# A change to a kernel

A Trainium2 kernel in raw Bass. Each change is traced through the code before it is run; then its result is given, and at the end why.

## The inputs

From the reference program:

~~~python
kernel_name = 'mk_decoder_preln_d2_seqx_r4_e046d4'
~~~

The reference program's inputs, by name, type and shape:

~~~text
x: float32 [4, 512, 512]
ctx_1024: float32 [4, 512, 256]
L0_attn_wq: float32 [2048, 512]
L0_attn_wk: float32 [512, 512]
L0_attn_wv: float32 [512, 512]
L0_attn_wo: float32 [512, 2048]
L0_xattn_Wq: float32 [128, 256]
L0_xattn_bq: float32 [128]
L0_xattn_Wk: float32 [128, 256]
L0_xattn_bk: float32 [128]
L0_ffn_lut: float32 [16]
L0_ffn_gate_idx: int32 [1376, 512]
L0_ffn_up_idx: int32 [1376, 512]
L0_ffn_down_idx: int32 [512, 1376]
L1_attn_W_attn: float32 [512, 1536]
L1_attn_W_proj: float32 [512, 512]
L1_attn_lambda_q1: float32 [512]
L1_attn_lambda_k1: float32 [512]
L1_attn_lambda_q2: float32 [512]
L1_attn_lambda_k2: float32 [512]
L1_xattn_in_proj_w: float32 [512, 256]
L1_xattn_conv_w: float32 [512, 4]
L1_xattn_conv_b: float32 [512]
L1_xattn_x_proj_w: float32 [48, 512]
L1_xattn_dt_proj_w: float32 [512, 16]
L1_xattn_dt_proj_b: float32 [512]
L1_xattn_A_log: float32 [512, 16]
L1_xattn_D: float32 [512]
L1_ffn_factors: float32 [8, 512, 512]
L1_ffn_bias: float32 [512]
~~~

## The kernel

This version passes the check below. Parts that the changes do not touch are left out, as marked.

~~~python
import math
from contextlib import ExitStack
import numpy as np
import concourse.bass as bass
from concourse import mybir
ALU = mybir.AluOpType
ACT = mybir.ActivationFunctionType
AX_X = mybir.AxisListType.X
F32 = mybir.dt.float32
F32R = mybir.dt.float32r
BF16 = mybir.dt.bfloat16
I32 = mybir.dt.int32
P = 128
B, T, D = 4, 512, 512
TT = T // P
# ... lines 16 to 18 left out
EPS = 1e-5
# ... lines 20 to 27 left out
DH, DHD = 16, 16
LAMBDA_INIT = 0.8 - 0.6 * math.exp(-0.3 * 0)
DI, DS, DC, DR = 512, 16, 4, 16
ET = DI // P
# ... lines 32 to 38 left out
class Ring:
    def __init__(self, full, free, steps, last_steps=None):
        self.full, self.free = full, free
        self.place, self.per = self.deal(steps)
        self.last_place = self.place if last_steps is None else self.deal(last_steps)[0]
# ... lines 44 to 56 left out
    def wait_free(self, eng, i, out=None, consumed=()):
# ... lines 58 to 64 left out
        for b, count in need.items():
            eng.wait_ge(self.free[b], i * self.per[b] + count + 1)
class Core:
    def __init__(self, nc):
        self.nc, self.taken = nc, []
    def sem(self, name):
        self.taken.append(self.nc.alloc_semaphore(name=name))
        return self.taken[-1]
    def sems(self, name, n):
        return [self.sem(f"{name}{k}") for k in range(n)]
    def clear(self):
        self.nc.clear_and_free_semaphores(self.taken)
        self.taken = []
        self.nc.all_engine_barrier()
class Consts:
    def __init__(self, sb):
        self.ident = sb("ident", [P, P], F32)
        self.ident_bf = sb("ident_bf", [P, P], BF16)
# ... lines 83 to 88 stand in the diff
        self.waited = core.sem(f"{tag}_ln_waited")
        self.var_ready = core.sem(f"{tag}_ln_var")
        self.rstd_ready = core.sem(f"{tag}_ln_rstd")
        self.xn_ready = core.sem(f"{tag}_ln_xn")
        self.stats = sb(f"{tag}_stats", [P, TT, 6], F32)
        self.mean_var = sb(f"{tag}_mean_var", [P, TT, 2], F32)
        self.var_eps = sb(f"{tag}_var_eps", [P, TT], F32)
        self.rstd = sb(f"{tag}_rstd", [P, TT], F32)
        self.xn = sb(f"{tag}_xn", [P, TT, D], F32)
def start_at_one(eng, *sems):
    for sem in sems:
        eng.sem_inc(sem, 1)
def wait_apart(eng, sem, value, waited):
    eng.wait_ge(sem, value)
    eng.sem_inc(waited, 1)
# ... lines 104 to 107 left out
def norm_stats(nc, dve, norm, x, i):
    for tt in range(TT):
        last = nc.vector.bn_stats(norm.stats[:, tt, :], x[:, i, tt, :])
    last.then_inc(norm.stats_done, 1)
    wait_apart(dve, norm.stats_done, i * 2 + 1, norm.waited)
    for tt in range(TT):
        last = nc.vector.bn_aggr(norm.mean_var[:, tt, :], norm.stats[:, tt, :])
    last.then_inc(norm.stats_done, 1)
    dve.wait_ge(norm.stats_done, i * 2 + 2)
    nc.vector.tensor_scalar(norm.var_eps[:], norm.mean_var[:, :, 1], EPS, None, ALU.add) \
        .then_inc(norm.var_ready, 1)
def norm_apply(nc, dve, norm, x, i):
    dve.wait_ge(norm.rstd_ready, i + 1)
# ... lines 121 to 126 stand in the diff
    norm_apply(nc, dve, norm, x, i)
def norm_gpsimd(nc, pool, norm, minus_half, i):
    pool.wait_ge(norm.var_ready, i + 1)
    nc.gpsimd.tensor_tensor(norm.rstd[:], norm.var_eps[:], minus_half[:], ALU.pow) \
        .then_inc(norm.rstd_ready, 1)
def norm_tensor(nc, pe, norm, ident, ring, banks, i, in_pass=None, tiles=range(KD)):
    pe.wait_ge(norm.xn_ready, (i + 1) * TT)
    for k in tiles:
        b, turn = ring.at(("xn", k), i if in_pass is None else in_pass)
        pe.wait_ge(ring.free[b], turn)
        for tt in range(TT):
            mm = nc.tensor.transpose(banks[b][:, tt * P:(tt + 1) * P],
                                     norm.xn[:, tt, k * P:(k + 1) * P], ident[:])
        mm.then_inc(ring.full[b], 1)
def stage_setup(core, sb, dram, x, consts):
# ... lines 142 to 144 left out
    with nc.Block() as block:
# ... lines 146 to 152 left out
        def _(dve):
            nc.vector.memset(consts.minus_half[:], -0.5)
# ... lines 155 to 158 left out
class Lookup:
    PER_PASS = CHUNKS // B
    STEPS = 5
    def __init__(self, core, sb, dram, scratch):
        self.nc, self.dram, self.scratch = core.nc, dram, scratch
        self.lut = sb("f_lut", [P, LUT], I32)
        self.lut_xor = sb("f_lut_xor", [P, LUT // 2], I32)
        self.idx = sb("f_idx", [P, 2, CH], I32)
        self.mask = sb("f_mask", [P, 4, CH], I32)
        self.picks = sb("f_picks", [P, LUT // 2, CH], I32)
        self.lut_in = core.sem("f_lut_in")
        self.lut_ready = core.sem("f_lut_ready")
        self.waited = core.sem("f_waited")
        self.idx_in = core.sems("f_idx_in", 2)
        self.step_done = core.sem("f_step")
        self.stored = core.sem("f_stored")
# ... lines 175 to 206 left out
    def pick(self, i, n):
# ... lines 208 to 212 left out
        for bit in range(1, 4):
            last = dve.tensor_scalar(mask[:, bit, :], self.idx[:, s, :], 1 << bit, None, ALU.bitwise_and)
        last.then_inc(self.step_done, 1)
        self.own_step(i, n, 1)
        for j in reversed(range(LUT // 2)):
            if j == 0:
                dve.wait_ge(self.stored, (i * self.PER_PASS + n) * 16 + 1)
            last = dve.tensor_scalar(picks[:, j, :], mask[:, 0, :], self.lut_xor[:, j:j + 1],
                                     self.lut[:, 2 * j:2 * j + 1], ALU.bitwise_and, ALU.bitwise_xor)
        last.then_inc(self.step_done, 1)
    def choose(self, i, n):
        for level in range(3):
            self.own_step(i, n, 2 + level)
            half = 1 << level
            for j in range(0, LUT // 2, 2 * half):
                last = self.nc.vector.copy_predicated(self.picks[:, j, :], self.mask[:, level + 1, :],
                                                      self.picks[:, j + half, :])
            last.then_inc(self.step_done, 1)
def stage_window_attention(core, sb, psum, dram, x, consts, scratch):
# ... lines 232 to 239 left out
    norm = Norm(core, sb, "a")
# ... lines 241 to 270 left out
    first = Ring(core.sems("a_first_full", 4), core.sems("a_first_free", 4), xn_steps + proj(0) + v_steps)
# ... lines 272 to 293 left out
    with nc.Block() as block:
# ... lines 295 to 306 left out
        def _(pe):
# ... lines 308 to 345 left out
            def weigh(i, g, tt):
                ring.wait_free(pe, i, ("pv", g, tt),
                               consumed=[("turn", g, tt, prev) for prev in range(min(tt, 1) + 1)])
                b, _ = ring.at(("pv", g, tt), i)
                for prev in range(min(tt, 1) + 1):
                    mm = nc.tensor.matmul(banks[b][:], v[:, tt - prev, g * HD:(g + 1) * HD],
                                          prob_t[:, tt % 2, prev, :],
                                          start=(prev == 0), stop=(prev == min(tt, 1)))
                mm.then_inc(ring.full[b], 1)
# ... lines 355 to 405 left out
        def _(act):
# ... lines 407 to 428 left out
            def features(ring, i):
                for k in (1, 3):
                    take(("xn", k), i, xn_t[:, k, :], ring)
# ... lines 432 to 469 left out
        def _(dve):
# ... lines 471 to 490 left out
            def features(ring, i):
                for k in (0, 2):
                    take(("xn", k), i, xn_t[:, k, :], ring)
# ... lines 494 to 540 left out
        def _(pool):
            def rope_sums(ring, in_pass, i, g, steps):
                for step in steps:
# ... lines 544 to 547 left out
                    nc.gpsimd.tensor_tensor(rope_b[:, s, :], rope_b[:, s, :], sin2[:], ALU.mult).then_inc(by_sin, 1)
# ... lines 549 to 577 left out
class WeightSplit:
    PER_PASS = 4
    SW = W_DOWN // (B * PER_PASS)
    def __init__(self, core, sb, scratch):
        self.nc, self.scratch = core.nc, scratch
        self.raw = sb("w_raw", [P, 2, self.SW], F32)
        self.hi = sb("w_hi", [P, 2, self.SW], F32R)
        self.lo = sb("w_lo", [P, 2, self.SW], F32R)
        self.raw_in = core.sems("w_raw_in", 2)
        self.rounded = core.sems("w_rounded", 2)
        self.subtracted = core.sems("w_subtracted", 2)
        self.stored = core.sems("w_stored", 2)
# ... lines 590 to 593 left out
    def load(self, sp, i, n):
        if n >= 2:
            sp.wait_ge(self.subtracted[n % 2], self.turn(i, n))
        sp.dma_start(self.raw[:, n % 2, :].bitcast(I32), self.scratch["weights"][:, self.columns(i, n)]) \
# ... lines 598 to 602 left out
    def subtract(self, pool, i, n):
        pool.wait_ge(self.rounded[n % 2], self.turn(i, n) + 1)
        self.nc.gpsimd.tensor_tensor(self.lo[:, n % 2, :], self.raw[:, n % 2, :], self.hi[:, n % 2, :].bitcast(F32),
                                     ALU.subtract).then_inc(self.subtracted[n % 2], 1)
    def store(self, sp, i, n):
        sp.wait_ge(self.subtracted[n % 2], self.turn(i, n) + 1)
        for name, tile in (("weights_hi", self.hi), ("weights_lo", self.lo)):
            sp.dma_start(self.scratch[name][:, self.columns(i, n)], tile[:, n % 2, :].bitcast(F32)) \
                .then_inc(self.stored[n % 2], 16)
# ... lines 612 to 618 stand in the diff
    w_rest_in = core.sem("b_in_w_rest")
    stored = core.sem("b_stored")
    STORES = 4 * 16
# ... lines 622 to 626 left out
    norm = Norm(core, sb, "b")
# ... lines 628 to 637 left out
    banks = [psum(f"b_bank{b}", [P, 512], F32) for b in range(NB)]
    xn_steps = [("xn", k) for k in range(KD)]
# ... lines 640 to 662 left out
    m_banks = [psum(f"m_bank{b}", [P, 512], F32) for b in range(4)]
# ... lines 664 to 679 left out
    factor_sum = sb("r_factor_sum", [P, KD, D], F32)
    factor_in = core.sems("r_factor_in", 2)
    factor_added = core.sem("r_factor_added")
# ... lines 683 to 688 stand in the diff
            ctx = dram["ctx_t"].rearrange("b (k p) t -> p b k t", p=P)
            sp.dma_start(ctx_t[:, 0], ctx[:, 0]).then_inc(w_in, 16)
            sp.dma_start(wq[:], dram["x_wq_t"].rearrange("(k p) o -> p k o", p=P)).then_inc(w_in, 16)
# ... lines 692 to 699 left out
            with sp.Fori(0, B) as i:
# ... lines 701 to 708 left out
                sp.dma_start(scratch["bc"][i], dbl[DR:DR + 2 * DS, :]).then_inc(stored, 16)
# ... lines 710 to 712 left out
                for ready, count, name, tile in ((d_u_ready, (i + 1) * ET, "y", d_u),
                                                 (delta_ready, (i + 1) * ET, "delta", delta),
                                                 (products, (i + 1) * ET + 1, "delta_u", delta_u)):
                    sp.wait_ge(ready, count)
                    sp.dma_start(scratch[name][i], tile[:]).then_inc(stored, 16)
# ... lines 718 to 720 left out
            sp.dma_start(scratch["factor_sum"], factor_sum[:]).then_inc(stored, 16)
# ... lines 722 to 724 left out
        def _(pe):
# ... lines 726 to 734 left out
            def weigh(i, tt):
                ring.wait_free(pe, i, ("out", tt), consumed=xn_steps + turn_steps if tt == 0 else ())
                b, _ = ring.at(("out", tt), i)
                for n in range(TT):
                    mm = nc.tensor.matmul(banks[b][:], xn_t[:, n, tt * P:(tt + 1) * P], att_t[:, n, :],
                                          start=(n == 0), stop=(n == TT - 1))
                mm.then_inc(ring.full[b], 1)
# ... lines 742 to 843 left out
        def _(dve):
            def add(i, tts):
# ... lines 846 to 853 left out
            def one_pass(i, more):
                for m in range(TT):
# ... lines 856 to 859 left out
                    nc.vector.tensor_scalar(neg_m[:, m:m + 1], mx[:, m:m + 1], -1.0, None, ALU.mult) \
# ... lines 861 to 867 left out
                for tap in range(1, DC):
                    for et in range(ET):
# ... lines 870 to 873 left out
                        nc.vector.scalar_tensor_tensor(
                            out=conv[:, et, :], in0=padded[:, et, tap:tap + T], scalar=cols[:, et, tap:tap + 1],
                            in1=conv[:, et, :], op0=ALU.mult, op1=ALU.add).then_inc(conv_step, 1)
                add(i, (0, 1, 2))
# ... lines 878 to 881 left out
                add(i, (3,))
                for et in range(ET):
                    b, turn = m_ring.at(("dt", et), i)
                    dve.wait_ge(m_ring.free[b], turn + 1)
                    nc.vector.scalar_tensor_tensor(out=e[:, et, :], in0=dt[:, et, :], scalar=-1.0, in1=dt[:, et, :],
# ... lines 887 to 892 stand in the diff
                                                   op0=ALU.subtract, op1=ALU.subtract).then_inc(log_step, 1)
                for et in range(ET):
                    dve.wait_ge(log_step, i * (2 * ET) + et + 1)
                    nc.vector.tensor_tensor(log1p[:, et, :], log1p[:, et, :], e[:, et, :], ALU.subtract) \
                        .then_inc(log_step, 1)
                for et in range(ET):
                    dve.wait_ge(log_step, i * (2 * ET) + ET + et + 1)
                    nc.vector.scalar_tensor_tensor(out=delta[:, et, :], in0=dt[:, et, :], scalar=0.0,
                                                   in1=log1p[:, et, :], op0=ALU.max, op1=ALU.add) \
# ... lines 902 to 904 left out
        def _(pool):
            def one_pass(i, more):
                for m in range(TT):
                    wait_apart(pool, rsum_ready, i * TT + m + 1, waited)
                    nc.gpsimd.tensor_scalar(att[:, m, :], att[:, m, :], rsum[:, m:m + 1], 1.0,
                                            ALU.mult, ALU.mult).then_inc(att_ready, 1)
                for s in range(2):
                    pool.wait_ge(factor_in[s], i * 16 + 16)
                    pool.wait_ge(factor_added, i * PER_PASS + s + 1)
                    nc.gpsimd.tensor_tensor(factor_sum[:], factor_sum[:], factor[:, s], ALU.add) \
                        .then_inc(factor_added, 1)
                split.subtract(pool, i, 0)
                split.subtract(pool, i, 1)
                wait_apart(pool, stored, i * STORES + 1, waited)
                for et in range(ET):
                    wait_apart(pool, u_ready, i * ET + et + 2, waited)
                    nc.gpsimd.tensor_scalar(d_u[:, et, :], u[:, et, :], cols[:, et, DC + 2:DC + 3], 1.0,
                                            ALU.mult, ALU.mult).then_inc(d_u_ready, 1)
                for et in range(ET):
                    wait_apart(pool, e_ready, i * ET + et + 1, waited)
                    nc.gpsimd.tensor_scalar(one_e[:, et, :], e[:, et, :], 1.0, 1.0, ALU.mult, ALU.add) \
# ... lines 926 to 931 stand in the diff
                        .then_inc(products, 1)
                split.subtract(pool, i, 2)
                split.subtract(pool, i, 3)
            norm_gpsimd(nc, pool, norm, consts.minus_half, 0)
# ... lines 936 to 938 left out
class Scan:
    N = 16 * 2 * B
    GROUPS = N // 4
    SLOTS = 5
    ROWS = 3
    def __init__(self, core, sb, psum, dram, scratch, consts):
        self.nc, self.dram, self.scratch, self.consts = core.nc, dram, scratch, consts
        self.a = sb("s_a", [P, ET, DS], F32)
        self.delta = sb("s_delta", [P, 2, 2, T], F32)
        self.delta_u = sb("s_delta_u", [P, 2, 2, T], F32)
        self.y = sb("s_y", [P, 2, T], F32)
        self.b_rows = sb("s_b_rows", [P, self.ROWS, 2, T], F32)
        self.c_parts = sb("s_c_parts", [P, T], F32R)
        self.c_raw = sb("s_c_raw", [P, T], F32)
        self.c_hi = sb("s_c_hi", [P, T], F32R)
        self.pick_raw = sb("s_pick_raw", [P, B * DS + 1], F32)
        self.c_pick = sb("s_c_pick", [P, B * DS], F32R)
        self.state = sb("s_state", [P, self.SLOTS, 2, T], F32)
        self.group = sb("s_group", [P, 2, 2, T], F32)
        self.decay = [psum(f"s_decay{k}", [P, T], F32) for k in range(2)]
        self.c_bank = [psum(f"s_c{k}", [P, T], F32) for k in range(2)]
        self.y_bank = [psum(f"s_y{k}", [P, T], F32) for k in range(2)]
        self.a_in = core.sem("s_a_in")
        self.a_step = core.sem("s_a_step")
        self.pick_in = core.sem("s_pick_in")
        self.delta_in = core.sems("s_delta_in", 2)
        self.delta_u_in = core.sems("s_delta_u_in", 2)
        self.y_in = core.sem("s_y_in")
        self.b_in = core.sems("s_b_in", self.ROWS)
        self.c_in = core.sem("s_c_in")
        self.picked = core.sem("s_picked")
        self.c_rounded = core.sem("s_c_rounded")
        self.c_split = core.sem("s_c_split")
        self.stored = core.sem("s_stored")
        self.decayed = core.sem("s_decayed")
        self.fed = core.sem("s_fed")
        self.scanned = core.sem("s_scanned")
        self.c_spread = core.sem("s_c_spread")
        self.weighed = core.sem("s_weighed")
        self.gathered = core.sem("s_gathered")
        self.summed = core.sem("s_summed")
        self.y_taken = core.sem("s_y_taken")
# ... lines 981 to 986 stand in the diff
    def load_half(self, sp, h):
        i, own, s = h // 2, slice(h % 2 * 2, h % 2 * 2 + 2), h % 2
        if h >= 2:
            sp.wait_ge(self.decayed, 32 * (h - 1))
        sp.dma_start(self.delta[:, s], self.scratch["delta"][i, :, own, :]).then_inc(self.delta_in[s], 16)
        if h >= 2:
            sp.wait_ge(self.fed, 16 * (h - 1))
        sp.dma_start(self.delta_u[:, s], self.scratch["delta_u"][i, :, own, :]).then_inc(self.delta_u_in[s], 16)
    def load_rows(self, sp, r):
# ... lines 996 to 998 left out
        sp.dma_start(self.b_rows[:, s], self.scratch["bc"][i, n:n + 2, :].rearrange("(o n) t -> o n t", o=1)
                     .broadcast_to([P, 2, T])).then_inc(self.b_in[s], 16)
    def load_y(self, sp, h):
        if h:
            sp.wait_ge(self.stored, h * 16)
        sp.dma_start(self.y[:], self.scratch["y"][h // 2, :, h % 2 * 2:h % 2 * 2 + 2, :]).then_inc(self.y_in, 16)
    def store_half(self, sp, h):
        sp.wait_ge(self.y_taken, 2 * h + 2)
        sp.dma_start(self.scratch["y"][h // 2, :, h % 2 * 2:h % 2 * 2 + 2, :], self.y[:]) \
            .then_inc(self.stored, 16)
    def sync(self, sp):
        self.load_half(sp, 0)
# ... lines 1011 to 1016 stand in the diff
                    self.load_y(sp, h)
                    if h + 1 < 2 * B:
# ... lines 1019 to 1049 left out
    def scalar_setup(self, act):
        act.wait_ge(self.a_in, 16)
        self.nc.scalar.activation(self.a[:], self.a[:], ACT.Exp).then_inc(self.a_step, 1)
        act.wait_ge(self.pick_in, 16)
        self.nc.scalar.copy(self.c_pick[:], self.pick_raw[:, 0:B * DS]).then_inc(self.picked, 1)
        act.wait_ge(self.c_in, P // DS * 16)
        self.nc.scalar.copy(self.c_hi[:], self.c_raw[:]).then_inc(self.c_rounded, 1)
        act.wait_ge(self.a_step, 2)
# ... lines 1058 to 1095 left out
    def gpsimd(self, pool, c):
        if c >= 2:
            self.gather(pool, c - 2)
        if c + 2 < self.N:
            self.feed(pool, c + 2)
# ... lines 1101 to 1103 left out
    def vector_setup(self, dve):
        dve.wait_ge(self.a_step, 1)
        self.nc.vector.tensor_scalar(self.a[:], self.a[:], -1.0, None, ALU.mult).then_inc(self.a_step, 1)
        dve.wait_ge(self.pick_in, 16)
        dve.wait_ge(self.c_rounded, 1)
        dve.scalar_tensor_tensor(out=self.c_parts[:], in0=self.c_hi[:].bitcast(F32),
                                 scalar=self.pick_raw[:, B * DS:B * DS + 1], in1=self.c_raw[:],
                                 op0=ALU.mult, op1=ALU.add).then_inc(self.c_split, 1)
    def scan(self, dve, c, e):
        u, s = 2 * c + e, c % self.SLOTS
# ... lines 1114 to 1116 left out
        dve.tensor_tensor_scan(self.state[:, s, e, :], self.decay[u % 2][:], self.state[:, s, e, :],
                               0.0, ALU.mult, ALU.add).then_inc(self.scanned, 1)
    def weigh(self, dve, c):
        s = c % self.SLOTS
        dve.wait_ge(self.scanned, 2 * c + 2)
        dve.wait_ge(self.c_spread, c + 1)
        row = self.c_bank[c % 2][:].rearrange("p (o t) -> p o t", o=1)
        dve.tensor_tensor(self.state[:, s], self.state[:, s], row.broadcast_to([P, 2, T]), ALU.mult) \
            .then_inc(self.weighed, 1)
    def take_y(self, dve, h):
        dve.wait_ge(self.y_in, (h + 1) * 16)
        dve.wait_ge(self.summed, 4 * h + 4)
        for e in range(2):
            dve.tensor_tensor(self.y[:, e, :], self.y_bank[e][:], self.y[:, e, :], ALU.add) \
                .then_inc(self.y_taken, 1)
    def vector(self, dve, c):
        self.scan(dve, c, 0)
        if c:
            self.weigh(dve, c - 1)
# ... lines 1136 to 1145 stand in the diff
    w_down = sb("c_w_down", [P, OT, D], F32)
    norm = Norm(core, sb, "c")
    xn_parts = sb("c_xn_parts", [P, 2, KD, T], F32R)
# ... lines 1149 to 1154 stand in the diff
    w_down_in = core.sem("c_w_down_in")
    xn_rounded = core.sem("c_xn_rounded")
    width = [min(P, INTER - o * P) for o in range(OT)]
# ... lines 1158 to 1174 left out
    def load_weights(eng, i, o):
        n = i * OT + o
        s, columns = n % SLOTS, slice(o * 2 * KD * P, o * 2 * KD * P + 2 * KD * width[o])
        for part, name in enumerate(("weights_hi", "weights_lo")):
            eng.dma_start(w_parts[:, s, part, 0:2 * KD * width[o]].bitcast(F32), scratch[name][:, columns]) \
                .then_inc(w_in[s], 16)
# ... lines 1181 to 1188 stand in the diff
        def _(pe):
            def wait_free(b, turn):
                if turn:
                    pe.wait_ge(free[b], turn)
            def features(i):
                pe.wait_ge(norm.xn_ready, (i + 1) * TT)
                for k in range(KD):
                    wait_free(k % 2, xn_turn(i, k))
                    for tt in range(TT):
                        mm = nc.tensor.transpose(banks[k % 2][:, tt * P:(tt + 1) * P],
                                                 norm.xn[:, tt, k * P:(k + 1) * P], consts.ident[:])
                    mm.then_inc(full[k % 2], 1)
            def fill(i, j):
# ... lines 1202 to 1206 left out
                if b == 0:
                    pe.wait_ge(w_in[n % SLOTS], (n // SLOTS + 1) * 32)
                wait_free(b, fill_turn(i, o))
                terms = [(k, w, x_) for k in range(KD) for w, x_ in ((0, 0), (0, 1), (1, 0))]
                for k, w, x_ in terms:
                    at = (b * KD + k) * width[o]
                    mm = nc.tensor.matmul(banks[b][0:width[o], :], w_parts[:, n % SLOTS, w, at:at + width[o]],
# ... lines 1214 to 1229 left out
            for i in range(B):
                for j in range(PIECES):
                    if j < FILLS:
                        fill(i, j)
                    elif j == XN_AT:
                        if i + 1 < B:
                            features(i + 1)
                    else:
                        down(i, *down_piece(j))
                    if i == 0 and j == 0:
                        scan.tensor_setup(pe)
                    for c in chunks[j]:
                        scan.tensor(pe, 32 * i + c)
            scan.tensor_end(pe)
        @block.scalar
        def _(act):
            def features(i):
                for k in range(KD):
                    act.wait_ge(full[k % 2], xn_turn(i, k) + 1)
                    nc.scalar.copy(xn_parts[:, 0, k, :], banks[k % 2][:]).then_inc(xn_rounded, 1)
# ... lines 1250 to 1253 left out
            def load_ahead(n):
                if n < B * OT:
                    if n >= SLOTS:
# ... lines 1257 to 1266 stand in the diff
                for j in range(PIECES):
                    for c in chunks[j]:
                        scan.scalar(act, 32 * i + c)
                    if j < FILLS and j % 2 == 1:
                        gate(i, j // 2)
                        if i * OT + j // 2 >= 1:
                            load_ahead(i * OT + j // 2 + SLOTS - 1)
                    if j == XN_AT and i + 1 < B:
                        features(i + 1)
        @block.vector
        def _(dve):
            def features(i):
                for k in range(KD):
                    dve.wait_ge(xn_rounded, i * KD + k + 1)
                    nc.vector.tensor_tensor(xn_parts[:, 1, k, :], banks[k % 2][:], xn_parts[:, 0, k, :].bitcast(F32),
                                            ALU.subtract).then_inc(free[k % 2], 1)
            def lift(i, o):
                dve.wait_ge(free[0], fill_turn(i, o) + 1)
                dve.wait_ge(full[1], fill_turn(i, o) + 1)
                nc.vector.tensor_tensor(h_t[0:width[o], o, :], banks[1][0:width[o], :],
                                        h_t[0:width[o], o, :], ALU.mult).then_inc(free[1], 1)
            def add(i, tt):
# ... lines 1289 to 1298 stand in the diff
                        lift(i, j // 2 - 1)
                    if j > FILLS and j != XN_AT + 1 and (j == XN_AT or down_piece(j)[1] == 0):
                        add(i, 1 if j == XN_AT else down_piece(j)[0] - 1)
                    if i + 1 < B and j == STATS_AT:
                        norm_stats(nc, dve, norm, x, i + 1)
                    if i + 1 < B and j == NORM_AT:
                        norm_apply(nc, dve, norm, x, i + 1)
                    for c in chunks[j]:
                        scan.vector(dve, 32 * i + c)
# ... lines 1308 to 1317 stand in the diff
                    if i + 1 < B and j == STATS_AT + 1:
                        norm_gpsimd(nc, pool, norm, consts.minus_half, i + 1)
# ... lines 1320 to 1326 stand in the diff
    GROUPS = DH // HG
    VD = D // DH
# ... lines 1329 to 1334 left out
    norm = Norm(core, sb, "d")
# ... lines 1336 to 1339 left out
    ks = sb("d_ks", [P, DH, T], F32R)
# ... lines 1341 to 1346 left out
    banks = [psum(f"d_bank{b}", [P, 512], F32) for b in range(4)]
    score = [psum(f"d_score{s}", [P, T], F32) for s in range(2)]
    acc = psum("d_acc", [P, T], F32)
    acc_sum = psum("d_acc_sum", [P, T], F32)
    ROWS = HG * TT
    ROWS_AT = ((0, 2), (2, 7), (7, 11), (11, 16))
    xn_steps = [("xn", k) for k in range(KD)]
# ... lines 1354 to 1368 left out
    first = Ring(core.sems("d_first_full", 4), core.sems("d_first_free", 4),
                 xn_steps + [("q", 0), ("k", 0), ("q", 1), ("k", 1)] + v_steps
                 + rows_steps(0, 0, ROWS) + [("neg", 0)])
# ... lines 1372 to 1380 left out
    exp_done = core.sems("d_exp_done", 2)
    acc_full = core.sem("d_acc_full")
# ... lines 1383 to 1388 stand in the diff
        def _(sp):
            for n, name in enumerate(("lq1", "lk1", "lq2", "lk2")):
# ... lines 1391 to 1398 left out
            def stack(ring, in_pass, g):
                for n, (rows, parts) in enumerate(((qs, (hi, lo, hi)), (ks, (hi, hi, lo)))):
                    b, turn = ring.at(("qk"[n], g), in_pass)
                    sp.wait_ge(ring.free[b], turn + 1)
                    for block_, part in enumerate(parts):
                        for j in range(HG):
                            sp.dma_start(rows[block_ * E2:(block_ + 1) * E2, g * HG + j, :].bitcast(F32),
                                         part[j * E2:(j + 1) * E2, n, :].bitcast(F32)) \
# ... lines 1407 to 1415 left out
        def _(pe):
# ... lines 1417 to 1446 left out
            def columns(n, g, st, half):
                if st == 0 and half == 0:
                    pe.wait_ge(max_in, n * 16 + 16)
                for s in range(2):
                    h = g * HG + 2 * half + s
                    pe.wait_ge(exp_done[s], n * FILLS + st * 2 + half + 1)
                    nc.tensor.matmul(score[s][:], ks[0:3 * E2 + 1, h, st * P:(st + 1) * P],
                                     qs[0:3 * E2 + 1, h, :], start=True, stop=True).then_inc(score_full[s], 1)
            def weigh(n, g, st, half):
                if half == 0:
                    if st == 0:
                        pe.wait_ge(acc_free, n + 1)
                    for s in range(2):
                        pe.wait_ge(exp_done[s], n * FILLS + st * 2 + 2 + 1)
                for j in range(HG):
                    h = g * HG + j
                    out = (acc_sum if half else acc)[j * VD:(j + 1) * VD, :]
                    left = consts.ones[:, 0:VD] if half else v[:, st, h * VD:(h + 1) * VD]
                    mm = nc.tensor.matmul(out, left, prob_t[:, st % 2, j, :], start=(st == 0), stop=(st == TT - 1))
                if half:
                    mm.then_inc(prob_used if st < TT - 1 else acc_full, 1)
# ... lines 1468 to 1522 left out
                values(first, 0, tt)
            for m in range(2):
# ... lines 1525 to 1530 stand in the diff
        @block.scalar
        def _(act):
            def features(ring, in_pass):
                for k in (1, 3):
                    b, turn = ring.at(("xn", k), in_pass)
                    act.wait_ge(ring.full[b], turn)
                    nc.scalar.copy(xn_t[:, k, :], banks[b][:]).then_inc(ring.free[b], 1)
# ... lines 1538 to 1560 left out
            def one_pass(i, more):
                for g in range(GROUPS):
# ... lines 1563 to 1573 left out
                    if g == 1 and more:
                        features(ring, i)
                    if g + 1 < GROUPS:
                        exponentials(n + 1, 0, 0)
                if more:
# ... lines 1579 to 1588 stand in the diff
                    high(first, 0, g, kind, g)
            for tt in (1, 3):
                values(first, 0, tt)
# ... lines 1592 to 1594 left out
        def _(dve):
            def features(ring, in_pass):
                for k in (0, 2):
                    b, turn = ring.at(("xn", k), in_pass)
                    dve.wait_ge(ring.full[b], turn)
                    nc.vector.tensor_copy(xn_t[:, k, :], banks[b][:]).then_inc(ring.free[b], 1)
# ... lines 1601 to 1605 left out
            def low(ring, in_pass, n, kind, g):
# ... lines 1607 to 1610 left out
                if m == 0:
                    ins = nc.vector.scalar_tensor_tensor(
                        out=lo[:, m, :], in0=banks[b][:], scalar=coef[:], in1=hi[:, m, :].bitcast(F32),
                        op0=ALU.mult, op1=ALU.subtract)
# ... lines 1615 to 1624 left out
            def negated(ring, in_pass, n, g):
# ... lines 1626 to 1629 left out
                nc.vector.tensor_scalar(neg_t[:], banks[b][0:HG * TT, 0:P], -1.0, None, ALU.mult) \
                    .then_inc(ring.free[b], 1)
            def finish(n, g):
# ... lines 1633 to 1635 left out
                nc.vector.scalar_tensor_tensor(out=out_t[:, g, :], in0=acc[:], scalar=1.0 - LAMBDA_INIT,
                                               in1=rsum[:], op0=ALU.mult, op1=ALU.mult).then_inc(acc_free, 1)
            def one_pass(i, more):
                for g in range(GROUPS):
# ... lines 1640 to 1649 left out
                    if rows_on:
                        negated(ring, i, n + 1, rg)
                    if g == 0 and more:
# ... lines 1653 to 1658 stand in the diff
                for tt in range(TT):
                    b, turn = ring.at(("out", tt), i)
# ... lines 1661 to 1668 stand in the diff
                red = nc.vector.tensor_tensor_reduce(lam_v[:, 2 * n, :], lam_v[:, 2 * n, :], lam_v[:, 2 * n + 1, :],
                                                     1.0, 0.0, ALU.mult, ALU.add, lam_s[:, n:n + 1])
            red.then_inc(lam_step, 1)
            dve.wait_ge(lam_step, 3)
            nc.vector.tensor_tensor(lam_s[:, 4:5], lam_s[:, 2:3], lam_s[:, 3:4], ALU.subtract) \
                .then_inc(lam_step, 1)
            dve.wait_ge(lam_step, 4)
            nc.vector.tensor_scalar(lam_s[:, 5:6], lam_s[:, 4:5], LAMBDA_INIT, rowsel[:, 1:2], ALU.add, ALU.mult) \
                .then_inc(lam_step, 1)
            dve.wait_ge(lam_step, 5)
            nc.vector.tensor_tensor(coef[:], rowsel[:, 0:1], lam_s[:, 5:6], ALU.subtract).then_inc(lam_step, 1)
# ... lines 1680 to 1688 left out
        def _(pool):
            def store_maxima(ring, in_pass, g):
                b, turn = ring.at(("neg", g), in_pass)
                wait_apart(pool, ring.free[b], turn + 1, waited)
                pool.dma_start(qs[3 * E2:3 * E2 + 1, g * HG:(g + 1) * HG, :]
                               .rearrange("o j (t c) -> o (j t) c", c=P).bitcast(F32),
                               neg_t[:].bitcast(F32)).then_inc(max_in, 16)
            def one_pass(i, more):
                for g in range(GROUPS):
                    if more or g + 1 < GROUPS:
# ... lines 1699 to 1708 stand in the diff
    z = sb("g_z", [P, ET, T], F32)
    gy = sb("g_gy", [P, ET, T], F32)
    y_in = core.sems("g_y_in", B)
    silu_done = core.sem("g_silu")
    gated = core.sem("g_gated")
    norm = Norm(core, sb, "r")
# ... lines 1715 to 1721 left out
    banks = [psum(f"r_bank{b}", [P, 512], F32) for b in range(8)]
    gate_steps = [("gate", tt) for tt in range(TT)]
    out_steps = [("out", tt) for tt in range(TT)]
    xn_steps = [("xn", k) for k in range(KD)]
    ring = Ring(core.sems("r_full", 8), core.sems("r_free", 8), gate_steps + out_steps + xn_steps, out_steps)
    first = Ring(core.sems("r_first_full", 8), core.sems("r_first_free", 8), gate_steps + xn_steps)
# ... lines 1728 to 1732 left out
    with nc.Block() as block:
        @block.sync
        def _(sp):
# ... lines 1736 to 1740 left out
            sp.dma_start(y[:, 0], scratch["y"][0]).then_inc(y_in[0], 16)
            sp.dma_start(factors[:], scratch["factor_sum"]).then_inc(factors_in, 16)
            sp.dma_start(bias[:], dram["bias"].rearrange("(o e) -> o e", o=1).broadcast_to([P, D])) \
                .then_inc(bias_in, 16)
            for b in range(1, B):
                sp.dma_start(y[:, b], scratch["y"][b]).then_inc(y_in[b], 16)
# ... lines 1747 to 1779 left out
        def _(act):
            def silu(i):
                act.wait_ge(gate_norm.xn_ready, (i + 1) * TT)
                act.wait_ge(gated, i * ET + 1)
                for et in range(ET):
                    nc.scalar.activation(z[:, et, :], gate_norm.xn[:, et, :], ACT.Silu).then_inc(silu_done, 1)
            def features(ring, in_pass):
                for k in range(KD):
                    b, turn = ring.at(("xn", k), in_pass)
                    act.wait_ge(ring.full[b], turn)
                    nc.scalar.copy(xn_t[:, k, :], banks[b][:]).then_inc(ring.free[b], 1)
            def one_pass(i, more, more2):
                if more2:
                    silu(i + 2)
                if more:
                    features(ring, i)
            silu(0)
            silu(1)
            features(first, 0)
            passes(act, one_pass)
        @block.gpsimd
        def _(pool):
            def gate(ring, in_pass, i, before=True):
# ... lines 1803 to 1806 left out
                for et in range(ET):
                    pool.wait_ge(silu_done, i * ET + et + 2)
                    nc.gpsimd.tensor_tensor(gy[:, et, :], y[:, i, et, :], z[:, et, :], ALU.mult).then_inc(gated, 1)
            def add_bias(i):
                pool.wait_ge(norm.xn_ready, (i + 1) * TT)
                for tt in range(TT):
                    nc.gpsimd.tensor_tensor(x[:, i, tt, :], x[:, i, tt, :], bias[:], ALU.add).then_inc(biased, 1)
            def one_pass(i, more, more2):
                if more:
                    norm_gpsimd(nc, pool, norm, consts.minus_half, i + 1)
                if more2:
                    norm_gpsimd(nc, pool, gate_norm, consts.minus_half, i + 2)
# ... lines 1819 to 1828 stand in the diff
            gate(first, 0, 1)
            pool.wait_ge(bias_in, 16)
# ... lines 1831 to 1833 left out
        def _(dve):
            def add_gated(ring, in_pass, i):
                for tt in range(TT):
                    b, turn = ring.at(("gate", tt), in_pass)
                    dve.wait_ge(ring.full[b], turn)
                    nc.vector.tensor_tensor(x[:, i, tt, :], banks[b][:], x[:, i, tt, :], ALU.add) \
# ... lines 1840 to 1844 left out
            def norm_gate(i):
                wait_apart(dve, silu_done, i * ET + 1, gate_norm.waited)
                norm_vector(nc, dve, gate_norm, x, i)
            def one_pass(i, more, more2):
                if more:
                    add_gated(ring, i, i + 1)
                    ready_for_norm(ring, i)
                    norm_vector(nc, dve, norm, x, i + 1)
                if more2:
                    norm_gate(i + 2)
                for tt in range(TT):
                    b, turn = ring.at(("out", tt), i)
                    dve.wait_ge(ring.full[b], turn)
                    dve.wait_ge(biased, i * TT + tt + 1)
# ... lines 1859 to 1866 stand in the diff
            passes(dve, one_pass)
def program(nc, dram):
    scratch = {
# ... lines 1870 to 1878 left out
    with ExitStack() as whole:
        core = Core(nc)
        def keeper(stack):
            return (lambda n, s, d: stack.enter_context(nc.sbuf_tensor(n, s, d)),
                    lambda n, s, d: stack.enter_context(nc.psum_tensor(n, s, d)))
# ... lines 1884 to 1896 stand in the diff
    out = {
        "x": v["x"], "ctx_t": c(v["ctx_1024"].transpose(0, 2, 1)),
# ... lines 1899 to 1937 left out
def kernel(**inputs):
# ... lines 1939 to 1942 left out
    dram = {n[3:]: nc.dram_tensor(n, a.shape, mybir.dt.from_np(a.dtype), kind="ExternalInput").ap()
            for n, a in arrays.items()}
    dram["out"] = nc.dram_tensor("out", [B, T, D], F32, kind="ExternalOutput").ap()
    program(nc, dram)
    return run_bass_kernel_spmd(nc, [arrays], core_ids=[0]).results[0]["out"]
~~~

## The check

Each version is built for the chip and then run in the instruction-level simulator with its race detector on. The run must end, and the outputs must be finite and agree with the reference within bounds. A version can fail by a data race, a semaphore race, a deadlock, NaN or inf, wrong values, a read of memory that it has not written, or a refusal by the build. The simulator fills memory that was never written with NaN and refuses most reads of bytes that still belong to an earlier tile. The race detector takes semaphore waits and drains, with what follows from them, as order. Queue order serves between TensorE's matmuls and transposes, except in the row-tile case below; on another engine it does not order a compute instruction's write after an earlier compute instruction's read, whatever the distance. It also counts as data races, when nothing orders them, two engines on one PSUM bank and 32-partition quadrant, reads included; two matmuls from different row tiles of one tiling mode into one bank and quadrant; and two Pool instructions in which different Q7 cores both read or both write the same 16 partitions, the cores being counted from each operand's start partition. A wait on an engine's compute instruction covers its earlier compute instructions. Most reads of SBUF or PSUM bytes last written under another tensor's name are refused, padding included.

## Change 1, to the kernel above

~~~diff
--- before.py
+++ after.py
@@ -83,6 +83,31 @@
         self.mask_bf = sb("mask_bf", [P, 2, 2 * P], BF16)
         self.minus_half = sb("minus_half", [P, TT], F32)
         self.ones = sb("ones", [P, D // DH], F32)
+class Ahead:
+    def __init__(self, sb, tag):
+        self.tag = tag
+        self.stats = sb(f"{tag}_stats", [P, TT, 6], F32)
+        self.mean_var = sb(f"{tag}_mean_var", [P, TT, 2], F32)
+        self.var_eps = sb(f"{tag}_var_eps", [P, TT], F32)
+        self.rstd = sb(f"{tag}_rstd", [P, TT], F32)
+    def taken_in(self, core):
+        self.nc = core.nc
+        self.stats_done = core.sem(f"{self.tag}_stats_done")
+        self.var_ready = core.sem(f"{self.tag}_var_ready")
+    def vector(self, dve, x, i):
+        for tt in range(TT):
+            last = self.nc.vector.bn_stats(self.stats[:, tt, :], x[:, i, tt, :])
+        last.then_inc(self.stats_done, 1)
+        dve.wait_ge(self.stats_done, 1)
+        for tt in range(TT):
+            last = self.nc.vector.bn_aggr(self.mean_var[:, tt, :], self.stats[:, tt, :])
+        last.then_inc(self.stats_done, 1)
+        dve.wait_ge(self.stats_done, 2)
+        self.nc.vector.tensor_scalar(self.var_eps[:], self.mean_var[:, :, 1], EPS, None, ALU.add) \
+            .then_inc(self.var_ready, 1)
+    def gpsimd(self, pool, minus_half):
+        pool.wait_ge(self.var_ready, 1)
+        self.nc.gpsimd.tensor_tensor(self.rstd[:], self.var_eps[:], minus_half[:], ALU.pow)
 class Norm:
     def __init__(self, core, sb, tag):
         self.stats_done = core.sem(f"{tag}_ln_stats")
@@ -121,6 +146,15 @@
     for tt in range(TT):
         nc.vector.tensor_scalar(norm.xn[:, tt, :], x[:, i, tt, :], norm.mean_var[:, tt, 0:1],
                                 norm.rstd[:, tt:tt + 1], ALU.subtract, ALU.mult) \
+            .then_inc(norm.xn_ready, 1)
+def norm_skip(dve, norm, count):
+    dve.sem_inc(norm.stats_done, 2 * count)
+    dve.sem_inc(norm.var_ready, count)
+    dve.sem_inc(norm.rstd_ready, count)
+def norm_ahead(nc, norm, ahead, x, i):
+    for tt in range(TT):
+        nc.vector.tensor_scalar(norm.xn[:, tt, :], x[:, i, tt, :], ahead.mean_var[:, tt, 0:1],
+                                ahead.rstd[:, tt:tt + 1], ALU.subtract, ALU.mult) \
             .then_inc(norm.xn_ready, 1)
 def norm_vector(nc, dve, norm, x, i):
     norm_stats(nc, dve, norm, x, i)
@@ -612,7 +646,7 @@
     def sync_end(self, sp):
         for done in self.stored:
             sp.wait_ge(done, B * (self.PER_PASS // 2) * 32 + 1)
-def stage_context(core, sb, psum, dram, x, consts, scratch):
+def stage_context(core, sb, psum, dram, x, consts, scratch, ahead):
     nc = core.nc
     ctx_t = sb("b_ctx_t", [P, B, KC, T], F32)
     w_in = core.sem("b_in_w")
@@ -683,6 +717,7 @@
     PER_PASS = RANK // B
     assert PER_PASS == 2
     split = WeightSplit(core, sb, scratch)
+    ahead["ffn_first"].taken_in(core)
     with nc.Block() as block:
         @block.sync
         def _(sp):
@@ -887,6 +922,8 @@
                                                    op0=ALU.mult, op1=ALU.min).then_inc(neg_abs, 1)
                 if more:
                     norm_vector(nc, dve, norm, x, i + 1)
+                else:
+                    ahead["ffn_first"].vector(dve, x, 0)
                 for et in range(ET):
                     dve.wait_ge(log_ready, i * ET + et + 1)
                     nc.vector.scalar_tensor_tensor(out=e[:, et, :], in0=one_e[:, et, :], scalar=1.0, in1=e[:, et, :],
@@ -926,6 +963,8 @@
                         .then_inc(one_e_ready, 1)
                 if more:
                     norm_gpsimd(nc, pool, norm, consts.minus_half, i + 1)
+                else:
+                    ahead["ffn_first"].gpsimd(pool, consts.minus_half)
                 for et in range(ET):
                     pool.wait_ge(delta_ready, i * ET + et + 1)
                     nc.gpsimd.tensor_tensor(delta_u[:, et, :], delta[:, et, :], u[:, et, :], ALU.mult) \
@@ -981,6 +1020,7 @@
     def sync_setup(self, sp):
         sp.dma_start(self.a[:], self.dram["m_a_log"].rearrange("(k p) n -> p k n", p=P)).then_inc(self.a_in, 16)
         sp.dma_start(self.pick_raw[:], self.dram["c_pick"]).then_inc(self.pick_in, 16)
+    def load_c(self, sp):
         for row in range(0, P, DS):
             sp.dma_start(self.c_raw[row:row + DS, :], self.scratch["bc"][row // DS % B, DS:2 * DS, :]) \
                 .then_inc(self.c_in, 16)
@@ -1011,6 +1051,8 @@
         for h in range(2 * B):
             for r in range(8 * h, 8 * h + 8):
                 self.load_rows(sp, r)
+                if r == 0:
+                    self.load_c(sp)
                 if r == 8 * h + 4:
                     if h:
                         self.store_half(sp, h - 1)
@@ -1136,10 +1178,7 @@
         self.scan(dve, c, 1)
         if c % 16 == 3 and c > 16:
             self.take_y(dve, c // 16 - 1)
-    def vector_end(self, dve):
-        self.weigh(dve, self.N - 1)
-        self.take_y(dve, 2 * B - 1)
-def stage_ffn(core, sb, psum, dram, x, consts, scratch):
+def stage_ffn(core, sb, psum, dram, x, consts, scratch, ahead):
     nc = core.nc
     SLOTS = 4
     w_parts = sb("c_w_parts", [P, SLOTS, 2, 2 * KD * P], F32R)
@@ -1149,6 +1188,7 @@
     h_t = sb("c_h_t", [P, OT, T], F32)
     scan = Scan(core, sb, psum, dram, scratch, consts)
     banks = [psum(f"c_bank{b}", [P, 512], F32) for b in range(2)]
+    ahead["diff_first"].taken_in(core)
     full = core.sems("c_full", 2)
     free = core.sems("c_free", 2)
     w_in = core.sems("c_w_in", SLOTS)
@@ -1181,8 +1221,8 @@
     with nc.Block() as block:
         @block.sync
         def _(sp):
+            scan.sync_setup(sp)
             load_weights(sp, 0, 0)
-            scan.sync_setup(sp)
             scan.sync(sp)
             scan.sync_end(sp)
         @block.tensor
@@ -1257,10 +1297,11 @@
                         i, o = divmod(n - SLOTS, OT)
                         act.wait_ge(full[1], fill_turn(i, o) + 1)
                     load_weights(act, *divmod(n, OT))
-            for n in range(1, SLOTS):
+            load_ahead(1)
+            features(0)
+            scan.scalar_setup(act)
+            for n in range(2, SLOTS):
                 load_ahead(n)
-            scan.scalar_setup(act)
-            features(0)
             act.dma_start(w_down[:].bitcast(I32), scratch["weights"][:, W_DOWN:].rearrange("p (o d) -> p o d", d=D)) \
                 .then_inc(w_down_in, 16)
             for i in range(B):
@@ -1289,10 +1330,10 @@
                 dve.wait_ge(full[tt % 2], down_turn(i, tt) + 1)
                 nc.vector.tensor_tensor(x[:, i, tt, :], banks[tt % 2][:], x[:, i, tt, :], ALU.add) \
                     .then_inc(free[tt % 2], 1)
-            norm_stats(nc, dve, norm, x, 0)
-            norm_apply(nc, dve, norm, x, 0)
+            norm_skip(dve, norm, 1)
+            norm_ahead(nc, norm, ahead["ffn_first"], x, 0)
+            features(0)
             scan.vector_setup(dve)
-            features(0)
             for i in range(B):
                 for j in range(PIECES):
                     if 2 <= j <= FILLS and j % 2 == 0:
@@ -1308,10 +1349,11 @@
                     if j == XN_AT and i + 1 < B:
                         features(i + 1)
                 add(i, TT - 1)
-            scan.vector_end(dve)
+            scan.weigh(dve, scan.N - 1)
+            ahead["diff_first"].vector(dve, x, 0)
+            scan.take_y(dve, 2 * B - 1)
         @block.gpsimd
         def _(pool):
-            norm_gpsimd(nc, pool, norm, consts.minus_half, 0)
             scan.gpsimd_setup(pool)
             for i in range(B):
                 for j in range(PIECES):
@@ -1320,7 +1362,8 @@
                     for c in chunks[j]:
                         scan.gpsimd(pool, 32 * i + c)
             scan.gpsimd_end(pool)
-def stage_diff_attention(core, sb, psum, dram, x, consts, scratch):
+            ahead["diff_first"].gpsimd(pool, consts.minus_half)
+def stage_diff_attention(core, sb, psum, dram, x, consts, scratch, ahead):
     nc = core.nc
     E2 = 2 * DHD
     HG = P // E2
@@ -1383,6 +1426,9 @@
     rsum_done = core.sem("d_rsum_done")
     acc_free = core.sem("d_acc_free")
     COPIES = 3 * HG * 16
+    ones_row = core.sem("d_ones_row")
+    for name in ("gate_first", "gate_second"):
+        ahead[name].taken_in(core)
     FILLS = HG // 2 * TT
     with nc.Block() as block:
         @block.sync
@@ -1525,6 +1571,7 @@
                 pe.wait_ge(stacked[m], COPIES + 1)
             rows(first, 0, 0, 0, ROWS)
             negate(first, 0, 0)
+            pe.wait_ge(ones_row, 1)
             columns(0, 0, 0, 0)
             first.wait_free(pe, 0, consumed=rows_steps(0, ROWS - TT, ROWS) + [("neg", 0)])
             passes(pe, one_pass)
@@ -1579,10 +1626,10 @@
                     values(ring, i, 1)
                     exponentials((i + 1) * GROUPS, 0, 0)
                     values(ring, i, 3)
+            features(first, 0)
             for n in range(2):
                 act.wait_ge(lam_step, 1)
                 nc.scalar.activation(lam_s[:, 2 + n:3 + n], lam_s[:, n:n + 1], ACT.Exp).then_inc(lam_step, 1)
-            features(first, 0)
             act.wait_ge(lam_step, 6)
             for g in range(2):
                 for kind in "qk":
@@ -1653,6 +1700,9 @@
                         norm_vector(nc, dve, norm, x, i + 1)
                     if g == 1 and more:
                         features(ring, i)
+                if not more:
+                    ahead["gate_first"].vector(dve, x, 0)
+                    ahead["gate_second"].vector(dve, x, 1)
                 finish(i * GROUPS + GROUPS - 1, GROUPS - 1)
                 if more:
                     values(ring, i)
@@ -1661,8 +1711,8 @@
                     dve.wait_ge(ring.full[b], turn)
                     nc.vector.tensor_tensor(x[:, i, tt, :], banks[b][:], x[:, i, tt, :], ALU.add) \
                         .then_inc(ring.free[b], 1)
-            nc.vector.memset(ks[3 * E2:3 * E2 + 1, :, :].bitcast(F32), 1.0)
-            norm_vector(nc, dve, norm, x, 0)
+            norm_skip(dve, norm, 1)
+            norm_ahead(nc, norm, ahead["diff_first"], x, 0)
             features(first, 0)
             dve.wait_ge(lam_in, 16 * 5)
             for n in range(2):
@@ -1699,10 +1749,13 @@
                         store_maxima(ring, i, (g + 1) % GROUPS)
                     if g == 0 and more:
                         norm_gpsimd(nc, pool, norm, consts.minus_half, i + 1)
-            norm_gpsimd(nc, pool, norm, consts.minus_half, 0)
+            pool.wait_ge(norm.xn_ready, TT)
+            nc.gpsimd.memset(ks[3 * E2:3 * E2 + 1, :, :].bitcast(F32), 1.0).then_inc(ones_row, 1)
             store_maxima(first, 0, 0)
             passes(pool, one_pass)
-def stage_gate_and_mix(core, sb, psum, dram, x, consts, scratch):
+            for name in ("gate_first", "gate_second"):
+                ahead[name].gpsimd(pool, consts.minus_half)
+def stage_gate_and_mix(core, sb, psum, dram, x, consts, scratch, ahead):
     nc = core.nc
     gate_norm = Norm(core, sb, "g")
     y = sb("g_y", [P, B, ET, T], F32)
@@ -1819,10 +1872,8 @@
                     gate(ring, i, i + 2)
                 if more:
                     add_bias(i + 1)
-            norm_gpsimd(nc, pool, gate_norm, consts.minus_half, 0)
             pool.wait_ge(y_in[0], 16)
             gate(first, 0, 0, before=False)
-            norm_gpsimd(nc, pool, gate_norm, consts.minus_half, 1)
             norm_gpsimd(nc, pool, norm, consts.minus_half, 0)
             for b in range(1, B):
                 pool.wait_ge(y_in[b], 16)
@@ -1859,8 +1910,10 @@
                     nc.vector.scalar_tensor_tensor(out=x[:, i, tt, :], in0=banks[b][:],
                                                    scalar=1.0 / math.sqrt(RANK), in1=x[:, i, tt, :],
                                                    op0=ALU.mult, op1=ALU.add).then_inc(ring.free[b], 1)
-            norm_gate(0)
-            norm_gate(1)
+            norm_skip(dve, gate_norm, 2)
+            norm_ahead(nc, gate_norm, ahead["gate_first"], x, 0)
+            dve.wait_ge(silu_done, ET + 1)
+            norm_ahead(nc, gate_norm, ahead["gate_second"], x, 1)
             add_gated(first, 0, 0)
             ready_for_norm(first, 0)
             norm_vector(nc, dve, norm, x, 0)
@@ -1884,13 +1937,17 @@
         sb, _ = keeper(whole)
         x = sb("x_res", [P, B, TT, D], F32)
         consts = Consts(sb)
+        ahead = {name: Ahead(sb, name) for name in ("ffn_first", "diff_first", "gate_first", "gate_second")}
         with ExitStack() as stage:
             sb, psum = keeper(stage)
             stage_setup(core, sb, dram, x, consts)
         core.clear()
-        for stage in (stage_window_attention, stage_context, stage_ffn, stage_diff_attention, stage_gate_and_mix):
+        with ExitStack() as held:
+            stage_window_attention(core, *keeper(held), dram, x, consts, scratch)
+        core.clear()
+        for stage in (stage_context, stage_ffn, stage_diff_attention, stage_gate_and_mix):
             with ExitStack() as held:
-                stage(core, *keeper(held), dram, x, consts, scratch)
+                stage(core, *keeper(held), dram, x, consts, scratch, ahead)
             core.clear()
 def laid_out(v):
     c = np.ascontiguousarray
~~~

### Trace

1. Hunks in order.
- New `Ahead`: four persistent SBUF tiles per tag, plus two semaphores per tag, taken in a stage.
- New `norm_skip`, `norm_ahead`.
- Context: last pass computes `ffn_first` from `x[:,0]` on Vector and Pool.
- Scan: `load_c` leaves `sync_setup` and follows `load_rows(0)`; `vector_end` is inlined around `diff_first`.
- FFN: Sync and Scalar prologues reordered; `features(0)` precedes `vector_setup`; Pool's `norm_gpsimd(...,0)` removed.
- Diff: ones row of `ks` moves from Vector to Pool with `ones_row`; Scalar `features` precedes the exps; `gate_first` and `gate_second` computed before the last `finish`.
- Gate: `norm_gate(0)`, `norm_gate(1)` replaced; two Pool norms removed.
- Driver: `ahead` built and passed.

2. Space and names. One `Ahead` holds 4·6·4 = 96, 32, 16 and 16 bytes, 160 per partition, 640 for four. Growth is small and the total cannot be formed. Names such as `ffn_first_stats` differ from `a_stats`. `ffn_first` is taken in context, `diff_first` in FFN and both gate tags in diff, each where its methods run. The window stage is called without `ahead`, matching its unchanged signature.

3. Is `x[:,0]` final when `ffn_first` is computed? The `else` runs in the pass with `more` false, taken as i=3; `passes` is left out. Batch 0 was added in pass 0. Later Vector waits such as `dve.wait_ge(log_step, i * (2 * ET) + et + 1)` are on later Vector instructions and cover those adds. Inside `vector`, stats_done reaches 1 after bn_stats and 2 after bn_aggr, each awaited before its reader. The new reads are therefore ordered.

4. Can the new Pool wait close a cycle in context? Pool has already issued `one_e`, and Vector's `ahead...vector` needs nothing from Pool. Vector then waits for the logs, which follow `one_e`. Pool's pow comes before its `delta_ready` waits. No cycle appears.

5. Does anything make `rstd` visible to the next stage? The pow has no increment. In context later Pool products are awaited, and that wait covers it. In FFN and diff the pow is Pool's last work. The unchanged diff pass already ends with Vector adds into `x` whose `ring.free` has no later printed waiter, and the next stage reads `x`; semaphores are also cleared before `all_engine_barrier`, so the printed scheme needs the block's end to finish every engine. The inside of that boundary is not printed. On this reading `rstd` is complete, and its bytes keep their persistent name.

6. Counts after `norm_skip(...,1)`: stats_done=2, var_ready=1, rstd_ready=1. For i=1, `norm_stats` waits 3 and 4, meeting 2+1 and 2+2; Pool waits var_ready 2; Vector waits rstd_ready 2. For i=3 the waits are 7 and 8, then 4 and 4, matching. Could Pool's rstd increment race with the skip? Pool first passes var_ready=2, whose last increment Vector issues after all the skip increments. They are ordered.

7. FFN start. `norm_ahead` writes four xn tiles and xn_ready=4; PE transposes k=0,1 into banks 0,1; Scalar rounds; Vector subtracts and frees. PE k=2 needs free[0], which Vector supplies because its `features(0)` now comes first, while Scalar's also comes before its setup. If Scalar or Vector alone had kept setup first, a_step could have crossed features; with both moved, Scalar does Exp (a_step 1), c_pick, c_hi, then waits a_step 2. Vector sees 1, negates to 2, and later sees c_rounded. That closes.

8. Does `load_c` arrive in time? SP issues `load_half(0)`, whose waits need h>=2, then `load_rows(0)`, then eight copies: c_in=128, equal to `P // DS * 16`. Row 0 is the first use of its slot among ROWS=3; the deciding lines of `load_rows` are partly omitted. No consumer is required before `load_c`. The c_raw bytes are still written fully, 8·16=128 partitions.

9. Weights: SP loads n=0, Scalar n=1, then 2 and 3 after setup. PE's fill for o=0 needs only n=0, and its tensor setup is after fill 0. Scalar's printed setup waits on DMA and Vector only, so the delay costs time alone. Lines 1058 onward are omitted.

10. FFN end. `weigh(N-1)` lets Pool gather its last group before Pool waits for diff_first.var_ready. Vector computes that before `take_y`, which needs PE's sum, which needs Pool's gather, already ahead of the new pow. `x[:,0]` was finished in pass 0, and later weigh waits cover those adds.

11. Diff ones row. E2=32, so the row is partition 96, with 16·512 fp32 elements; a Pool memset in SBUF is legal and touches one Q7 core's partitions. Readers are `ks[0:3 * E2 + 1, ...]` in `columns`, and PE now does `pe.wait_ge(ones_row, 1)` just before the first. Do the earlier `rows` matmuls read row 96? That body is omitted; qs row 96 is not written until `store_maxima`, after `negate`, so reading 97 rows would already read unwritten bytes. SP's stack copies cover partitions 0 to 95 only. Pool's wait for xn_ready=4 is met by `norm_ahead`, needing no Pool work.

12. Diff prologue on Scalar: features k=1,3 wait only on PE, which waits on xn_ready. Vector also does features before the lam chain. lam_step goes 1, then 2 and 3 on Scalar, then 4, 5, 6; values are unchanged. The four xn banks are distinct, so no free is needed between them.

13. Gate statistics in diff's last pass read `x[:,0]` and `x[:,1]`, added in passes 0 and 1; pass 2's norm waits cover both. The last adds touch only batch 3. Each tag has its own tiles and semaphores.

14. Gate stage. `norm_skip(...,2)` gives 4, 2, 2; batch 2 then waits 5, 6, 3, 3, as written. xn for batch 1 overwrites what `silu(0)` reads: the old wait was `i * ET + 1` at i=1, the new one is ET+1, the same 5, with `silu_done` starting at one as Pool's `et + 2` implies. `silu(1)` needs xn_ready 8 and gated 5, which `gate(first, 0, 0)` supplies. Does `add_gated` overwrite `x[:,0]` under the new normalising reads? It waits for the gate matmul, which follows gy, z, silu(0) and xn_ready=4, after those reads. Closed by `act.wait_ge(gate_norm.xn_ready, (i + 1) * TT)`.

15. Values: the precomputed statistics use the same operations and the same batches as before, and nothing changes those batches between. The forecast is a pass. The riskiest new access is the next stage's read of the unsignalled `rstd`, closed by the stage boundary that the final residual adds already need; the ones row comes next, closed by `pe.wait_ge(ones_row, 1)`. What remains uncertain lies in omitted bodies.

Verdict before the run: it passes the check (chance of passing: 83 in 100).

### Result

The version failed with a semaphore race.

~~~text
SemaphoreRace: Pool (I-13787) waits for semaphore $109 g_silu >= 2, which can be met by PE (I-13495) (incremented it to 1), Activation (I-13722) (incremented it to 2) and also by Activation (I-13722) (incremented it to 2), Activation (I-13723) (incremented it to 3), Activation (I-13724) (incremented it to 4), Activation (I-13725) (incremented it to 5): on hardware the wait may pass after either.
~~~

## Trying a fix

PE's I-13495 raises g_silu from 0 to 1, the start on which every count rests; Activation's I-13722 to I-13725 are the four ET increments of `silu(0)`, up to 5. Pool's I-13787 waits for 2, the `et + 2` of `gate` at i=0, et=0. Nothing orders PE's increment before Activation's, so two Activation increments could also meet it. Before the change, `norm_gate(0)` made Vector wait for 0 * ET + 1 = 1 ahead of the `xn_ready` increments that `silu(0)` awaits. The change replaced that call and kept only the second batch's wait, `ET + 1`. A repair must order the start before `silu(0)`. Vector's wait for 1 ahead of `gate_first` does so on the old path. No other printed replacement drops such a wait.

~~~diff
--- before.py
+++ after.py
@@ -1912,4 +1912,5 @@
                                                    op0=ALU.mult, op1=ALU.add).then_inc(ring.free[b], 1)
             norm_skip(dve, gate_norm, 2)
+            dve.wait_ge(silu_done, 1)
             norm_ahead(nc, gate_norm, ahead["gate_first"], x, 0)
             dve.wait_ge(silu_done, ET + 1)
~~~

Vector passes 1 only on PE's increment, since Activation's come after `xn_ready` reaches TT, which follows this wait. Pool's 2 is then PE's plus Activation's first; Activation's later increments follow that one. The wait for `ET + 1` precedes the second batch's `xn_ready`, so it stays exact. No count or space changes, and PE's start likely waits on nothing from Vector. A fault in this last stage that the message hid remains possible, the omitted `ready_for_norm` included. Chance of passing: 90 in 100.

The patched version passed the check.

The run confirms that Vector's wait for 1 ends the race, and the rest of the last stage, with its omitted `ready_for_norm`, passes the check; the patched version was not run on a chip. The patch removes the race by adding real order; it does not repair a wrong value, since a chip would compute the same without it. The try's "must order the start before `silu(0)`" is stricter than the rule: for the printed waits, a start ordered before Activation's second increment would do. It gives up only Vector's freedom to start the `gate_first` normalising before the seed. Scalar could instead wait for 1 at the head of `silu(0)`.

## Why change 1 failed

The deciding rule is the message's: different increments must not be able to meet one wait. An increment that a wait does not count is safe if it is ordered after the wait or after the increments that the wait counts. Pool's wait for 2 counts the seed and Activation's first increment; Activation's second was ordered after neither the wait nor the seed. In the passing kernel the `wait_apart` inside `norm_gate(0)` put all of them after the seed.

On a chip (not run) the arithmetic shows no harm. PE adds only one, so a count of et+2 always contains at least et+1 Silus, and 5 at least four. A late PE increment only delays a waiter. Both ways by which the message says the wait may pass leave `z[:, 0]` written, so only the checker objects.

The trace in hindsight. Step 14 went wrong. It compared the old and new waits only for batch 1 ("the new one is ET+1, the same 5") and took the rest from "`silu_done` starting at one as Pool's `et + 2` implies". It assumed that the seed was already in place and never asked what ordered it before Scalar's increments.

No Silu result is needed for batch 0, so the wait that left with `norm_gate(0)` did no data work; it could only bring the seed into the order. `norm_skip` replaces nothing on `silu_done`. Listing the waits that left with each removed call would have shown this.

Step 15 then ranked `rstd` and the ones row as riskiest, and missed the seeded counter. The data argument of step 14 holds: at least four Silus precede the second `norm_ahead`, and the batch-1 wait is indeed 5.

To carry over. When a change removes a first-trip wait on a semaphore that another engine seeds to one, check the waits that remain, even if no data depends on the one removed. Each increment that such a wait does not count is safe if it is ordered after that wait, or after all the increments that it counts, the seed included.
